# A change to a kernel

A Trainium2 kernel in raw Bass. Each change is traced through the code before it is run; then its result is given, and at the end why.

## The inputs

From the reference program:

~~~python
kernel_name = 'mk_sandwich_d1_jaxref_r8_fd2ae2'
~~~

The reference program's inputs, by name, type and shape:

~~~text
L0_attn_x: float32 [16, 512, 128]
L0_attn_Wq: float32 [128, 128]
L0_attn_bq: float32 [128]
L0_attn_Wk: float32 [128, 128]
L0_attn_bk: float32 [128]
L0_attn_Wv: float32 [128, 128]
L0_attn_bv: float32 [128]
L0_attn_Wp: float32 [128, 128]
L0_attn_bp: float32 [128]
L0_attn_rel_bias_table: float32 [32, 16]
L0_ffn_ln1_scale: float32 [128]
L0_ffn_ln1_shift: float32 [128]
L0_ffn_wq: float32 [128, 128]
L0_ffn_wk: float32 [128, 128]
L0_ffn_wv: float32 [128, 128]
L0_ffn_wo: float32 [128, 128]
L0_ffn_bo: float32 [128]
L0_ffn_ln2_scale: float32 [128]
L0_ffn_ln2_shift: float32 [128]
L0_ffn_gate_w: float32 [128, 8]
L0_ffn_w1: float32 [8, 128, 256]
L0_ffn_w2: float32 [8, 128, 256]
L0_ffn_w3: float32 [8, 256, 128]
~~~

## The kernel

This version passes the check below. Parts that the changes do not touch are left out, as marked.

~~~python
from contextlib import ExitStack
import numpy as np
import concourse.bass as bass
from concourse import mybir
F32 = mybir.dt.float32
BF16 = mybir.dt.bfloat16
U32 = mybir.dt.uint32
ALU = mybir.AluOpType
ACT = mybir.ActivationFunctionType
AX_X = mybir.AxisListType.X
B, T, C = 16, 512, 128
H = 16
D = C // H
P = 128
NT = T // P
PAIRS = H // 2
GROUPS = 4
# ... lines 18 to 24 left out
STACK = ROWS + MROWS
BUCKETS = 32
BAND = 384
NEAR = 2 * P
LOW, HIGH = 176, 240
MASKED = -1e30
EXPERTS, HID = 8, 256
HALVES = HID // P
VCOL = 16
NORMS = 6
RING = 3
PBUF = 3
# ... lines 37 to 130 stand in the diff
        key = (s[0], s[2]) if s[0] == "max" else s[0]
        count[key] = count.get(key, 0) + 1
# ... lines 133 to 140 left out
    spread = lambda x: np.broadcast_to(x[None, :, None, :], (2, D, PAIRS, T)).reshape(P, T)
# ... lines 142 to 149 left out
    eye = np.eye(P)
# ... lines 151 to 154 left out
    before = np.arange(EXPERTS)[None, :] < np.arange(EXPERTS)[:, None]
# ... lines 156 to 166 left out
def sandwich(nc, din, const, out):
    ctx = ExitStack()
    with ctx:
        def sb(name, shape, dt=F32):
            return ctx.enter_context(nc.sbuf_tensor(name, shape, dt))
# ... lines 172 to 184 left out
        h_sorted = [scratch(f"h_sorted{i}", [SORTED, C], F32) for i in range(2)]
        y_sorted = [scratch(f"y_sorted{i}", [SORTED, C], F32) for i in range(2)]
        cos_t, sin_t = sb("cos_t", [P, T]), sb("sin_t", [P, T])
        eye = sb("eye", [P, P])
# ... lines 189 to 192 left out
        table = sb("table", [BUCKETS + 1, H])
# ... lines 194 to 198 left out
        at = [sum(sizes[:i]) for i in range(5)]
        expert_ids = small[:, at[0]:at[1]].rearrange("p (t e) -> p t e", t=NT)
        thresholds = small[:, at[1]:at[2]].rearrange("p (e m) -> p e m", e=EXPERTS)
        before = small[:, at[2]:at[3]].rearrange("p (e f) -> p e f", e=EXPERTS)
# ... lines 203 to 206 left out
        wo = [sb(f"wo{i}", [P, C]) for i in range(2)]
        wq_rot, wk_rot = sb("wq_rot", [P, C]), sb("wk_rot", [P, C])
        bias_cols = sb("bias_cols", [P, 4])
        ln_cols = sb("ln_cols", [P, 4])
        bv_col = sb("bv_col", [P, 1])
        bo_row = [sb(f"bo_row{i}", [P, C]) for i in range(2)]
# ... lines 213 to 225 stand in the diff
        k_stack = [sb(f"k_stack{i}", [P, PAIRS, T], BF16) for i in range(2)]
        v_flat = [sb(f"v_aug{i}", [P, (NT * H + 1) * VCOL]) for i in range(2)]
# ... lines 228 to 235 left out
        ctxT = sb("ctxT", [P, GROUPS, T])
# ... lines 237 to 251 left out
        end = sb("end", [P, EXPERTS])
# ... lines 253 to 257 left out
        passed = sb("passed", [P, TILES, EXPERTS])
        tile_f = sb("tile_f", [P, TILES])
# ... lines 260 to 269 stand in the diff
        bias_half = [flat[:, H * NEAR:H * NEAR + PAIRS * HIGH].rearrange("p (r m) -> p r m", r=PAIRS),
                     ctxT[:, :, :].rearrange("p g n -> p (g n)")[:, 0:PAIRS * HIGH].rearrange("p (r m) -> p r m", r=PAIRS)]
# ... lines 272 to 280 stand in the diff
        consts_ready, stack_cleared, ones_set = sem("consts_ready"), sem("stack_cleared"), sem("ones_set")
        tiles_cleared, sorted_cleared = sem("tiles_cleared"), sem("sorted_cleared")
# ... lines 283 to 285 left out
        var_ready, normed_ready, normed_turned, hT_ready = (sem(n) for n in ("var_ready", "normed_ready", "normed_turned", "hT_ready"))
        k_proj, q_proj, v_proj, k_read, q_read, v_ready = (
            sem(n) for n in ("k_proj", "q_proj", "v_proj", "k_read", "q_read", "v_ready"))
        summed, rounded, rest_ready, split_done, bounced = (
            several(n) for n in ("summed", "rounded", "rest_ready", "split_done", "bounced"))
        stack_in, m_in = several("stack_in"), several("m_in")
# ... lines 292 to 294 left out
        values_done, ctxT_copied = sem("values_done"), sem("ctxT_copied")
# ... lines 296 to 298 left out
        gate_ready, gate_read, gap_ready, gap_exp_ready = (sem(n) for n in ("gate_ready", "gate_read", "gap_ready", "gap_exp_ready"))
        taken_ready, ranked, rank_read, placed, scattered = (
            sem(n) for n in ("taken_ready", "ranked", "rank_read", "placed", "scattered"))
        w_in, h_in, y_out = several("w_in", WBUF), several("h_in"), several("y_out")
        h_turned, hT_tile_ready, up_ready, tanh_ready, gated_ready, hidden_ready = (
            sem(n) for n in ("h_turned", "hT_tile_ready", "up_ready", "tanh_ready", "gated_ready", "hidden_ready"))
        down_done, y_copied, gathered = sem("down_done"), sem("y_copied"), sem("gathered")
        recalled, result_summed, stored = sem("recalled"), sem("result_summed"), sem("stored")
# ... lines 307 to 334 stand in the diff
            s = WHEN[b, l]
            return ATTENTIONS[s - 2] if s >= 2 else None
        with nc.Block() as block:
            @block.sync
            def _(sp):
# ... lines 340 to 406 left out
                def fetch_w(s, b, i):
# ... lines 408 to 412 left out
                    sp.dma_start(wbuf[:, n % WBUF, :], din["expert_weights"][bass.ds(e, 1), :, :].rearrange(
                        "e p n -> (e p) n")).then_inc(w_in[n % WBUF], 16)
                def fetch_h(s, b, c):
# ... lines 416 to 433 stand in the diff
                    sp.wait_ge(x1_spilled, 16 * (b + 1))
# ... lines 435 to 437 left out
                def store(s, b):
# ... lines 439 to 446 left out
                sp.wait_ge(stored, 16 * B)
            @block.tensor
# ... lines 449 to 458 stand in the diff
                    for i in range(2):
                        for half in range(2):
                            ins = transpose(slot[:, 0, NEAR * i + P * half:NEAR * i + P * half + P],
                                            bias_whole[:, h + i, P * (1 - half):P * (2 - half)], eye[:, :])
                    ins.then_inc(bias_turned, 1)
# ... lines 464 to 470 stand in the diff
                    pe.wait_ge(normed_ready, turn["norm", b, (0, 3, 4)[l]])
                    for t in range(NT):
                        ins = transpose(slot[:, 0, P * t:P * t + P], normed[l][:, t, :], eye[:, :])
                    ins.then_inc(normed_turned, 1)
                def project_k(s, slot, b, l):
# ... lines 476 to 485 left out
                def project_v(s, slot, b, l):
# ... lines 487 to 493 stand in the diff
                def rows(e, n=STACK):
# ... lines 495 to 520 left out
                def exp_piece(s, slot, b, l, g, n):
# ... lines 522 to 547 left out
                                             start=False, stop=(a == 1))
# ... lines 549 to 567 stand in the diff
                    pe.wait_ge(ctxT_copied, GROUPS * (WHEN[b, l] + 1))
# ... lines 569 to 589 left out
                def rank(s, slot, b):
# ... lines 591 to 596 left out
                               stop=(t == NT - 2))
# ... lines 598 to 630 stand in the diff
            @block.scalar
            def _(act):
                def load(dst, src, loaded):
                    act.dma_start(dst, src).then_inc(loaded, 16)
# ... lines 635 to 658 left out
                def clear_sorted():
# ... lines 660 to 678 stand in the diff
                        if b == 0 and l == 1:
                            act.wait_ge(rest_loaded, 16 * REST_LOADS)
                        col = 2 * (l - 1)
                        nc.scalar.activation(hT[l][:, :], slot[:, 0, :], ACT.Identity, bias=ln_cols[:, col + 1:col + 2],
                                             scale=ln_cols[:, col:col + 1]).then_inc(hT_ready, 1)
# ... lines 684 to 723 left out
                def exp_piece(s, slot, b, l, g, i):
# ... lines 725 to 733 left out
                    if pairs == 1:
                        src, dst = src[:, :, 0, :], dst[:, :, 0, :]
                    nc.scalar.activation(dst, src, ACT.Exp, scale=SCALE).then_inc(exp_done, 1)
                def values(s, b, l, g, kt):
                    if kt == NT - 1:
# ... lines 739 to 745 stand in the diff
                    nc.scalar.activation(ctx_ch[:, :], slot[:, 0, :], ACT.Copy).then_inc(ctx_copied, 1)
# ... lines 747 to 783 stand in the diff
                def step(ins):
# ... lines 785 to 808 left out
# ... lines 809 to 815 stand in the diff
                            pool.wait_ge(setup_step, 4)
                        else:
                            pool.wait_ge(normed_ready, turn["norm", b - 1, 2])
# ... lines 819 to 825 left out
                    if n == 2:
                        if b >= 1:
                            pool.wait_ge(y_read, turn["attended", b - 1, 1])
                        step(apply(u, x1, 2, 2))
# ... lines 830 to 837 stand in the diff
                        step(apply(result, result, 5, 5))
                        pool.wait_ge(recalled, 32 * (b + 1))
                        nc.gpsimd.tensor_tensor(result[:, :, :], result[:, :, :], x1_back[:, :, :], ALU.add).then_inc(normed_ready, 1)
# ... lines 841 to 865 left out
                def scatter(s, b, i):
# ... lines 867 to 874 left out
                    nc.gpsimd.indirect_dma_start(h_sorted[b % 2], bass.IndirectOffsetOnAxis(ap=rows_u[:, b, i:i + 1], axis=0),
                                                 normed[2][:, i % NT, :], None).then_inc(scattered, 16)
                def gather(s, b, i):
                    if i == 0:
                        for half in range(2):
# ... lines 880 to 885 stand in the diff
                for s in steps:
# ... lines 887 to 889 left out
            def _(dve):
# ... lines 891 to 895 left out
                nc.vector.memset(table[BUCKETS:BUCKETS + 1, :], MASKED).then_inc(setup_step, 1)
                dve.wait_ge(table_loaded, 48)
                nc.vector.tensor_tensor(table[0:BUCKETS, :], table[0:BUCKETS, :], table_far[:, :],
# ... lines 899 to 905 stand in the diff
# ... lines 906 to 945 left out
                def project_v(s, slot, b, l):
                    if b == 0 and l == 0:
                        nc.vector.tensor_copy(bv_wide, bv_col[:, 0:1].broadcast_to([P, C])).then_inc(bv_wide_ready, 1)
                        dve.wait_ge(rest_loaded, 16 * REST_LOADS)
                        nc.vector.tensor_copy(eye_bf[:, :], eye[:, :])
# ... lines 951 to 957 stand in the diff
# ... lines 958 to 998 left out
                def attended(s, slot, b, l):
                    dve.wait_ge(y_ready, turn[s])
                    src = slot[:, 0, :].rearrange("p (t c) -> p t c", t=NT)
# ... lines 1002 to 1008 stand in the diff
                        if b >= 1:
                            dve.wait_ge(normed_ready, turn["norm", b - 1, 4])
# ... lines 1011 to 1041 left out
                def put_in_place(s, b):
# ... lines 1043 to 1055 left out
                    nc.vector.tensor_reduce(tile_f[:, :], passed[:, :, :], AX_X, ALU.add)
# ... lines 1057 to 1074 stand in the diff
                    for k in range(2):
# ... lines 1076 to 1078 left out
                        step(ins)
# ... lines 1080 to 1089 stand in the diff
            "L0_ffn_ln2_shift", "L0_ffn_gate_w"]
# ... lines 1091 to 1104 left out
    up = np.concatenate([inputs["L0_ffn_w1"], inputs["L0_ffn_w2"]], axis=2)
    down = np.asarray(inputs["L0_ffn_w3"]).reshape(EXPERTS, HALVES, P, C).transpose(0, 2, 1, 3).reshape(EXPERTS, P, HALVES * C)
# ... lines 1107 to 1123 left out
~~~

## The check

Each version is built for the chip and then run in the instruction-level simulator with its race detector on. The run must end, and the outputs must be finite and agree with the reference within bounds. A version can fail by a data race, a semaphore race, a deadlock, NaN or inf, wrong values, a read of memory that it has not written, or a refusal by the build. The simulator fills memory that was never written with NaN and refuses most reads of bytes that still belong to an earlier tile.

## Change 1, to the kernel above

~~~diff
--- before.py
+++ after.py
@@ -37,94 +37,136 @@
 EBUF = 4
 NBUF = 2
 UNITS = EXPERTS * HALVES
+BANKS = 7
 TILE = P
 TILES = 2 * T // TILE + EXPERTS - 1
-CHUNK = 5
-CHUNKS = TILES // CHUNK
+CHUNK = 4
+CHUNKS = -(-TILES // CHUNK)
 SORTED = TILES * TILE
-WBUF = 3
+WBUF = 4
+HBUF = 3
 WCOLS = 2 * HID + HALVES * C
 MAX_PIECES = [(0, 0, 2), (1, 0, 2), (2, 0, 1), (2, 1, 1), (3, 0, 1), (3, 1, 1)]
 EXP_PIECES = [(0, 0, 1), (0, 1, 1), (1, 0, 1), (1, 1, 1), (2, 0, 2), (3, 0, 2)]
 PIECES = len(MAX_PIECES)
-VALUES_AFTER = {2: [(0, 0)], 4: [(0, 1)], 5: [(0, 2)], 0: [(1, 3)]}
-LAST_VALUES_AFTER = {3: [(0, 0)], 5: [(0, 1)], 0: [(1, 3)]}
+VALUES_AFTER = {4: [(0, 0), (0, 1)], 0: [(1, 2), (1, 3)]}
 SPLIT_AT, TURN_AT = 0, 2
 HEADS_MAXED = [0]
 for _, _, _n in MAX_PIECES:
     HEADS_MAXED.append(HEADS_MAXED[-1] + 2 * _n)
 ATTENTIONS = [(0, 0)] + [a for b in range(1, B) for a in ((b, 0), (b - 1, 1))] + [(B - 1, 1)]
 WHEN = {a: s for s, a in enumerate(ATTENTIONS)}
+END = len(ATTENTIONS)
+def near(b):
+    return WHEN[b, 1] - WHEN[b, 0] == 2
 def attention_steps():
     groups = [(b, l, g) for b, l in ATTENTIONS for g in range(GROUPS)]
-    first = [("max", *groups[0], i) for i in range(PIECES)] + [("split_max", *groups[0])]
-    first += [("max", *groups[1], i) for i in range(PIECES)]
-    first.insert(-3, ("turn_max", *groups[0]))
-    order = [(-0.1, s) for s in first]
-    for k in range(len(groups)):
+    order = []
+    def put(k, i, n, step):
+        order.append(((k + (i + n / 8) / PIECES) / GROUPS, step))
+    for k, (b, l, g) in enumerate(groups):
+        first = k - (2 if l == 1 and near(b) else 3)
         for i in range(PIECES):
-            steps = [("max", *groups[k + 2], i)] if k + 2 < len(groups) else []
-            if i == SPLIT_AT and k + 1 < len(groups):
-                steps.append(("split_max", *groups[k + 1]))
-            steps.append(("exp", *groups[k], i))
-            after = LAST_VALUES_AFTER if k + 1 == len(groups) else VALUES_AFTER
-            steps += [("values", *groups[k - back], kt) for back, kt in after.get(i, ()) if k >= back]
-            if i == TURN_AT and k + 1 < len(groups):
-                steps.append(("turn_max", *groups[k + 1]))
-            order += [((k + (i + n / len(steps)) / PIECES) / GROUPS, s) for n, s in enumerate(steps)]
-    end = len(ATTENTIONS)
-    return order + [(end, ("values", *groups[-1], kt)) for kt in (2, 3)]
+            put(first, i, 0, ("max", b, l, g, i))
+            put(k, i, 2, ("exp", b, l, g, i))
+            for n, (back, kt) in enumerate(VALUES_AFTER.get(i, ())):
+                put(k + back, i, 3 + n, ("values", b, l, g, kt))
+        put(first + 1, SPLIT_AT, 1, ("split_max", b, l, g))
+        put(first + 1, TURN_AT, 5, ("turn_max", b, l, g))
+    return order
 def spread(steps, first, last):
     return [(first + (last - first) * k / len(steps), s) for k, s in enumerate(steps) if s]
+BREAKS = (0, 2, 4)
+BREAK_KINDS = ("context", "context_back", "attended", "to_channels", "project_k", "project_q", "project_v", "gate", "rank",
+               "turn_h", "up", "down")
+def at_breaks(steps):
+    out, last = [], -1e9
+    for t, s in sorted(steps, key=lambda s: s[0]):
+        t = max(t, last + 1e-6)
+        if s[0] in BREAK_KINDS and 0 <= t < END:
+            breaks = [(k + (i + 0.8) / PIECES) / GROUPS for k in (int(t * GROUPS), int(t * GROUPS) + 1) for i in BREAKS]
+            before, after = [x for x in breaks if x <= t], [x for x in breaks if x > t]
+            if not (before and t - before[-1] < 1e-3):
+                t = after[0]
+        out.append((t, s))
+        last = t
+    return out
 def projection_steps(b, l):
     split = [("split", b, l, i, stage) for stage in range(3) for i in range(2)]
     return [("to_channels", b, l), ("project_k", b, l), ("project_q", b, l)] + split
 def output_steps(b, l):
     return [("context", b, l, 0), ("context", b, l, 1), ("context_back", b, l), ("attended", b, l)]
 def expert_steps(b, first, dt):
-    out = [(first + dt * n, ("tile", b, n)) for n in range(TILES + 2)]
-    out += [(first + dt * (max(i - 1, -1) + 0.3), ("fetch_w", b, i)) for i in range(TILES)]
-    out += [(first + dt * (CHUNK * max(c - 1, 0) + 0.1 if c > 1 else -1), ("fetch_h", b, c)) for c in range(CHUNKS)]
-    out += [(first + dt * (CHUNK * c + CHUNK + 1.9), ("put", b, c)) for c in range(CHUNKS)]
+    out = [(first + dt * (CHUNK * c - 1), ("turn_h", b, c)) for c in range(CHUNKS)]
+    for n in range(TILES):
+        out += [(first + dt * n, ("up", b, n)), (first + dt * (n + 0.3), ("mul", b, n))]
+        out += [(first + dt * (n + 1.4), ("down", b, n))]
     return out
+def fetch_steps(b, first, dt):
+    out = [(first + dt * (n - WBUF + 1.7 if n >= WBUF else -2.5), ("fetch_w", b, n)) for n in range(TILES)]
+    out += [(first + dt * (CHUNK * c - CHUNK - 0.5 if c >= 2 else -2.2), ("fetch_h", b, c)) for c in range(CHUNKS)]
+    return out + [(first + dt * (min(CHUNK * c + CHUNK, TILES) + 0.8), ("put", b, c)) for c in range(CHUNKS)]
+LAST = {11: (0.0, 0.85, 1.5, 2.97, 0.09, 4.6), 12: (0.0, 0.25, 0.8, 2.5, 0.085, 4.0), 13: (0.0, 0.25, 0.65, 2.05, 0.07, 3.35),
+        14: (0.0, 0.15, 0.4, 1.68, 0.027, 2.2), 15: (0.1, 0.15, 0.4, 1.7, 0.02, 2.2)}
 def batch_steps(b):
     s0, s1 = WHEN[b, 0], WHEN[b, 1]
     third = b == 2
-    out = [(s0 - (1.8 if third else 2.6), ("load", b))]
+    chains = [[(s0 - (1.69 if third else 2.6), ("load", b))]]
     if b == 0:
-        out += spread([("stats", b, 0), ("norm", b, 0)] + projection_steps(b, 0) + [("project_v", b, 0), ("stack_in", b, 0)], -2, -1)
-        out += [(-1, ("turn_bias", h)) for h in range(0, H, 2)] + [(-0.5, ("split_bias",))]
+        chains.append(spread([("stats", b, 0), ("norm", b, 0)] + projection_steps(b, 0)
+                             + [("project_v", b, 0), ("stack_in", b, 0)], -2, -1))
+        chains.append([(-1, ("turn_bias", h)) for h in range(0, H, 2)] + [(-0.8, ("split_bias",))])
     else:
-        out += spread([("stats", b, 0), None, ("norm", b, 0)], s0 - (1.72 if third else 2.1), s0 - (1.55 if third else 1.7))
-        out += spread(projection_steps(b, 0), s0 - (1.5 if third else 1.6), s0 - 1.1)
-        out += [(s0 - 0.95, ("stack_in", b, 0)), (s0 - 0.93, ("project_v", b, 0))]
-    near = s1 - s0 == 2
+        chains.append(spread([("stats", b, 0), None, ("norm", b, 0)], s0 - (1.6 if third else 1.85), s0 - (1.5 if third else 1.7))
+                      + spread(projection_steps(b, 0), s0 - (1.45 if third else 1.65), s0 - 1.1)
+                      + [(s0 - 0.99, ("stack_in", b, 0)), (s0 - 0.9, ("project_v", b, 0))])
     back = output_steps(b, 0) + [("stats", b, 1), ("norm", b, 1), ("spill", b, 0), ("stats", b, 2), ("norm", b, 3)]
-    out += spread(back, s0 + 1.045, s0 + (1.3 if near else 1.6))
-    out += spread(projection_steps(b, 1), s0 + (1.3 if near else 1.6), s0 + (1.46 if near else 2.0))
-    out += [(s1 - (0.54 if near else 0.95), ("stack_in", b, 1)), (s1 - (0.53 if near else 0.93), ("project_v", b, 1))]
-    out += [(s0 + 2.3, ("norm", b, 2))]
-    late = b >= B - 2
-    mix = output_steps(b, 1) + [("stats", b, 4), ("norm", b, 4), ("spill", b, 1), ("to_channels", b, 2), ("gate", b), None,
-                                ("weigh", b), ("rank", b), None, ("place", b)]
-    out += spread(mix, s1 + 1.045, s1 + (1.45 if late else 1.6))
-    t0 = s1 + (1.45 if late else 1.6)
-    out += spread([("scatter", b, i) for i in range(8)], t0, t0 + (0.2 if late else 0.4))
-    t1 = t0 + (0.3 if late else 0.5)
-    dt = 0.04 if late else 0.085
-    out += expert_steps(b, t1, dt)
-    t2 = t1 + dt * (TILES + 3)
-    out += [(t2 - 0.2, ("recall", b))]
-    out += spread([("gather", b, i) for i in range(8)] + [("finish", b), ("stats", b, 5), None, ("norm", b, 5), ("store", b)],
-                  t2, t2 + (0.4 if late else 0.6))
-    return out
+    if near(b):
+        chains.append(spread(back, s0 + 1.045, s0 + 1.22) + spread(projection_steps(b, 1), s0 + 1.22, s0 + 1.46)
+                      + [(s0 + 1.47, ("stack_in", b, 1)), (s0 + 1.475, ("project_v", b, 1))])
+    else:
+        chains.append(spread(back, s0 + 1.045, s0 + 1.6) + spread(projection_steps(b, 1), s0 + 1.62, s0 + 1.97)
+                      + [(s1 - 0.99, ("stack_in", b, 1)), (s1 - 0.9, ("project_v", b, 1))])
+    chains.append([(s0 + 2.3, ("norm", b, 2))])
+    out_at, mix_at, sort_at, tiles_at, dt, sum_at = LAST.get(b, (0.0, 0.85, 1.5, 3.3, 0.1, 5.1))
+    mix = [("stats", b, 4), ("norm", b, 4), ("spill", b, 1), ("to_channels", b, 2), None, ("gate", b), None, ("weigh", b), ("rank", b),
+           None, ("place", b)]
+    s1 += 1.045
+    tiles_at -= 0.045 + 1
+    sum_at -= 0.045 + 1
+    chains.append(spread(output_steps(b, 1), s1 + out_at, s1 + out_at + 0.2) + spread(mix, s1 + mix_at, s1 + sort_at - 0.02)
+                  + spread([("scatter", b, i) for i in range(2 * NT)], s1 + sort_at, s1 + min(sort_at + 0.5, tiles_at - 0.05)))
+    chains.append(expert_steps(b, s1 + tiles_at, dt))
+    chains.append(fetch_steps(b, s1 + tiles_at, dt))
+    chains.append([(s1 + sum_at - 0.1, ("recall", b))])
+    chains.append(spread([("gather", b, i) for i in range(2 * NT)], s1 + sum_at, s1 + sum_at + (0.5 if b < 13 else 0.1))
+                  + spread([("finish", b), ("stats", b, 5), None, ("norm", b, 5), None, ("store", b)],
+                           s1 + sum_at + (0.7 if b < 13 else 0.11), s1 + sum_at + (1.0 if b < 13 else 0.2)))
+    return [s for chain in chains for s in at_breaks(chain)]
 def every_step():
     steps = attention_steps() + [s for b in range(B) for s in batch_steps(b)]
     steps = [s for _, s in sorted(steps, key=lambda s: s[0])]
     steps.insert(steps.index(("load", 0)) + 1, ("band",))
     return steps
-RING_KINDS = ("max", "turn_max", "exp", "context", "context_back", "attended", "to_channels", "project_k", "project_q",
-              "project_v", "gate", "rank", "tile", "turn_bias")
+TWO_BANKS = ("max", "exp", "context", "rank")
+ONE_BANK = ("turn_max", "context_back", "attended", "to_channels", "project_v", "gate", "turn_h", "up", "down", "turn_bias")
+def banks_of(step):
+    if step[0] in ("project_k", "project_q"):
+        return 2 - step[2]
+    return 2 if step[0] in TWO_BANKS else 1 if step[0] in ONE_BANK else 0
+def placed_in_banks(steps):
+    pos = {s: i for i, s in enumerate(steps)}
+    free_at, user, out = [-1] * BANKS, [None] * BANKS, {}
+    for i, s in enumerate(steps):
+        n = banks_of(s)
+        if n:
+            free = sorted((k for k in range(BANKS) if free_at[k] < i), key=lambda k: free_at[k])
+            banks = sorted(free[:n])
+            assert len(banks) == n, s
+            out[s] = banks, [user[k] for k in banks if user[k]]
+            for k in banks:
+                free_at[k], user[k] = pos[("mul", *s[1:])] if s[0] == "up" else i, s
+    return out
 def numbered(steps):
     count, out = {}, {}
     for s in steps:
@@ -213,13 +255,15 @@
         gate_w = sb("gate_w", [P, EXPERTS])
         minus_half = sb("minus_half", [P, NT])
         x = [sb(f"x_{i}", [P, NT, C]) for i in range(2)]
-        x1, u, u2, branch = (sb(n, [P, NT, C]) for n in ("x1", "u", "u2", "branch"))
-        normed = [sb(f"normed{i}", [P, NT, C]) for i in range(3)]
+        x1, u, u2 = (sb(n, [P, NT, C]) for n in ("x1", "u", "u2"))
+        normed = [sb(f"normed{i}", [P, NT, C]) for i in range(2)]
+        normed.append(normed[0])
         stats_t = sb("stats_t", [P, NT, 6])
         mean_var = sb("mean_var", [P, NORMS, NT, 2])
         var_eps = sb("var_eps", [P, NORMS, NT])
         rstd = sb("rstd", [P, NORMS, NT])
-        hT = [sb(f"hT{i}", [P, T]) for i in range(3)]
+        hT = [sb(f"hT{i}", [P, T]) for i in range(2)]
+        hT.append(hT[1])
         qk_f, qk_rest = sb("qk_f", [P, 2, T]), sb("qk_rest", [P, 2, T])
         q_parts, k_parts = sb("q_parts", [P, 3, T], BF16), sb("k_parts", [P, 3, T], BF16)
         q_stack = [sb(f"q_stack{i}", [P, PAIRS, T], BF16) for i in range(2)]
@@ -260,10 +304,11 @@
         tile_expert = sb("tile_expert", [P, 2, TILES], U32)
         wbuf = sb("wbuf", [P, WBUF, WCOLS])
         h_tiles = sb("h_tiles", [P, 2, CHUNK, C])
-        hT_tile = sb("hT_tile", [P, 2, TILE])
-        gated, hidden = sb("gated", [P, 2, HALVES, TILE]), sb("hidden", [P, 2, HALVES, TILE])
+        hT_tile = sb("hT_tile", [P, 2, CHUNK * TILE])
+        gated, hidden = sb("gated", [P, HBUF, HALVES, TILE]), sb("hidden", [P, HBUF, HALVES, TILE])
         y_tiles = sb("y_tiles", [P, 2, CHUNK, C])
         y_rows = sb("y_rows", [P, 2, NT, C])
+        branch = y_rows[:, 0, :, :]
         result, x1_back = sb("result", [P, NT, C]), sb("x1_back", [P, NT, C])
         flat = probs[:, :, :, :].rearrange("p a b n -> p (a b n)")
         bias_whole = flat[:, 0:H * NEAR].rearrange("p (h m) -> p h m", h=H)
@@ -272,9 +317,9 @@
         onehot = x1[:, :, :].rearrange("p t c -> p (t c)")[0:BUCKETS + 1, 0:BAND]
         band = u2[:, :, :].rearrange("p t c -> p (t c)")[0:H, 0:BAND]
         consts_f = y_rows[:, :, :, :].rearrange("p k t c -> p (k t c)")
-        bv_wide = branch[:, 0, :]
-        ring = [ctx.enter_context(nc.psum_tensor(f"ring{i}", [P, 2, T], F32)) for i in range(RING)]
-        single = [ctx.enter_context(nc.psum_tensor(f"single{i}", [P, T], F32)) for i in range(2)]
+        bv_wide = normed[1][:, 0, :]
+        banks = ctx.enter_context(nc.psum_tensor("banks", [P, BANKS, T], F32))
+        single = ctx.enter_context(nc.psum_tensor("single", [P, T], F32))
         table_loaded, front_loaded, rest_loaded = (sem(n) for n in ("table_loaded", "front_loaded", "rest_loaded"))
         setup_step, setup_mm, bv_wide_ready, bv_mm = sem("setup_step"), sem("setup_mm"), sem("bv_wide_ready"), sem("bv_mm")
         bias_turned, bias_copied, bias_split = sem("bias_turned"), sem("bias_copied"), sem("bias_split")
@@ -307,28 +352,30 @@
         all_sems = range(min(s.num for s in sems), max(s.num for s in sems) + 1)
         steps = every_step()
         turn = numbered(steps)
-        uses = [s for s in steps if s[0] in RING_KINDS]
-        place = {s: i for i, s in enumerate(uses)}
+        place = {s: i for i, s in enumerate(steps)}
+        banked = placed_in_banks(steps)
         FRONT_LOADS, REST_LOADS = 10, 15
         def slot_of(step):
-            return ring[place[step] % RING]
+            had = banked[step][0]
+            return banks[:, had[0]:had[0] + 1, :] if len(had) == 1 else banks[:, had[0]:had[1] + 1:had[1] - had[0], :]
+        def latest(step, *kinds):
+            return next((turn[s] for s in reversed(steps[:place[step]]) if (s[0], *s[2:]) in kinds), 0)
         def heads(b, g, i):
             return (GROUPS * b + g) * NT * GH + HEADS_MAXED[i + 1]
-        def tile_count(b, n):
-            return TILES * b + n + 1
+        def tiles_to(chunk):
+            return TILES * (chunk // CHUNKS) + CHUNK * (chunk % CHUNKS)
+        def tiles_in(c):
+            return min(CHUNK, TILES - CHUNK * c)
         def consumed(step):
             kind, a = step[0], step[1:]
             if kind == "max":
                 b, l, g, i = a
                 return maxed[l], heads(b, g, i) if l == 0 else turn[step]
-            if kind == "tile":
-                b, n = a
-                if n == 0:
-                    return hT_tile_ready, tile_count(b, 0)
-                return (hidden_ready, tile_count(b, n - 1)) if n <= TILES else (y_copied, tile_count(b, TILES - 1))
+            if kind == "up":
+                return hidden_ready, turn[step]
             return {"turn_max": m_copied, "exp": exp_done, "context": ctx_ready, "context_back": ctx_copied, "attended": y_read,
                     "to_channels": hT_ready, "project_k": k_read, "project_q": q_read, "project_v": v_ready, "gate": gate_read,
-                    "rank": rank_read, "turn_bias": bias_copied}[kind], turn[step]
+                    "rank": rank_read, "turn_h": hT_tile_ready, "down": y_copied, "turn_bias": bias_copied}[kind], turn[step]
         def prob_index(b, l, g, kt):
             return NT * (GROUPS * WHEN[b, l] + g) + kt
         def older(b, l):
@@ -416,18 +463,18 @@
                     n = CHUNKS * b + c
                     sp.wait_ge(scattered, 16 * 2 * NT * (b + 1))
                     if n >= 2:
-                        sp.wait_ge(h_turned, CHUNK * (n - 1))
-                    sp.dma_start(h_tiles[:, n % 2, :, :], h_sorted[b % 2][CHUNK * TILE * c:CHUNK * TILE * (c + 1), :].rearrange(
-                        "(i p) c -> p i c", p=TILE)).then_inc(h_in[n % 2], 16)
+                        sp.wait_ge(h_turned, n - 1)
+                    rows = h_sorted[b % 2][CHUNK * TILE * c:TILE * (CHUNK * c + tiles_in(c)), :]
+                    sp.dma_start(h_tiles[:, n % 2, 0:tiles_in(c), :], rows.rearrange("(i p) c -> p i c", p=TILE)).then_inc(h_in[n % 2], 16)
                 def put(s, b, c):
                     n = CHUNKS * b + c
-                    sp.wait_ge(y_copied, CHUNK * (n + 1))
+                    sp.wait_ge(y_copied, tiles_to(n) + tiles_in(c))
                     if b == 0 and c == 0:
                         sp.wait_ge(sorted_cleared, 16 * 4 * CHUNKS)
                     if b >= 2:
                         sp.wait_ge(gathered, 16 * 2 * NT * (b - 1))
-                    sp.dma_start(y_sorted[b % 2][CHUNK * TILE * c:CHUNK * TILE * (c + 1), :].rearrange("(i p) c -> p i c", p=TILE),
-                                 y_tiles[:, n % 2, :, :]).then_inc(y_out[n % 2], 16)
+                    rows = y_sorted[b % 2][CHUNK * TILE * c:TILE * (CHUNK * c + tiles_in(c)), :]
+                    sp.dma_start(rows.rearrange("(i p) c -> p i c", p=TILE), y_tiles[:, n % 2, 0:tiles_in(c), :]).then_inc(y_out[n % 2], 16)
                 def recall(s, b):
                     if b >= 1:
                         sp.wait_ge(stored, 16 * b)
@@ -449,10 +496,9 @@
             def _(pe):
                 mm, transpose = nc.tensor.matmul, nc.tensor.transpose
                 def claim(step):
-                    i = place[step]
-                    if i >= RING:
-                        pe.wait_ge(*consumed(uses[i - RING]))
-                    return ring[i % RING]
+                    for user in banked[step][1]:
+                        pe.wait_ge(*consumed(user))
+                    return slot_of(step)
                 def turn_bias(s, slot, h):
                     if h == 0:
                         pe.wait_ge(band_read, 16)
@@ -464,7 +510,7 @@
                 def to_channels(s, slot, b, l):
                     if b == 0 and l == 0:
                         pe.wait_ge(setup_step, 3)
-                        mm(single[0][0:H, 0:BAND], table[:, :], onehot, start=True, stop=True).then_inc(setup_mm, 1)
+                        mm(single[0:H, 0:BAND], table[:, :], onehot, start=True, stop=True).then_inc(setup_mm, 1)
                         pe.wait_ge(front_loaded, 16 * FRONT_LOADS)
                     if b == 0 and l == 1:
                         pe.wait_ge(consts_ready, 1)
@@ -487,7 +533,8 @@
                     if b == 0 and l == 0:
                         pe.wait_ge(rest_loaded, 16 * REST_LOADS)
                         pe.wait_ge(bv_wide_ready, 1)
-                        mm(single[1][:, 0:C], bv_wide, wo[0][:, :], start=True, stop=True).then_inc(bv_mm, 1)
+                        pe.wait_ge(setup_step, 4)
+                        mm(single[:, BAND:BAND + C], bv_wide, wo[0][:, :], start=True, stop=True).then_inc(bv_mm, 1)
                     for t in range(NT):
                         ins = mm(slot[:, 0, P * t:P * t + P], hT[l][:, P * t:P * t + P], wv[l][:, :], start=True, stop=True)
                     ins.then_inc(v_proj, 1)
@@ -549,19 +596,18 @@
                     ins.then_inc(exp_scores, 1)
                 def values(s, b, l, g, kt):
                     group = GROUPS * WHEN[b, l] + g
-                    acc = single[group % 2]
                     pe.wait_ge(exp_done, turn["exp", b, l, g, {0: 1, 1: 3, 2: 4, 3: 5}[kt]])
                     if kt == 0:
                         if group == 0:
                             pe.wait_ge(ones_set, 1)
-                        if group >= 2:
-                            pe.wait_ge(ctxT_copied, group - 1)
+                        if group >= 1:
+                            pe.wait_ge(ctxT_copied, group)
                     if g == 0 and kt == 0:
                         pe.wait_ge(v_ready, turn["project_v", b, l])
                     queries = T - P * kt
                     for j in range(GH):
                         at = VCOL * (H * kt + GH * g + j)
-                        ins = mm(acc[32 * j:32 * j + 2 * VCOL, P * kt:T], v_flat[WHEN[b, l] % 2][:, at:at + 2 * VCOL],
+                        ins = mm(single[32 * j:32 * j + 2 * VCOL, P * kt:T], v_flat[WHEN[b, l] % 2][:, at:at + 2 * VCOL],
                                  probs[:, prob_index(b, l, g, kt) % PBUF, j, 0:queries], start=(kt == 0), stop=(kt == NT - 1))
                     ins.then_inc(values_done, 1)
                 def context(s, slot, b, l, k):
@@ -598,33 +644,34 @@
                     for t in range(NT):
                         ins = mm(slot[:, 1, 0:EXPERTS], counting[:, 1, :], taken[:, t, :], start=(t == 0), stop=(t == NT - 1))
                     ins.then_inc(ranked, 1)
-                def tile(s, slot, b, n):
-                    if n >= 2:
-                        i = TILES * b + n - 2
-                        pe.wait_ge(hidden_ready, i + 1)
-                        for k in range(HALVES):
-                            col = 2 * HID + C * k
-                            ins = mm(slot[:, 1, TILE:TILE + C], hidden[:, i % 2, k, :], wbuf[:, i % WBUF, col:col + C],
-                                     start=(k == 0), stop=(k == HALVES - 1))
-                        ins.then_inc(down_done, 1)
-                    if n < TILES:
-                        chunk = CHUNKS * b + n // CHUNK
-                        pe.wait_ge(h_in[chunk % 2], 16 * (chunk // 2 + 1))
-                        transpose(slot[:, 1, 0:TILE], h_tiles[:, chunk % 2, n % CHUNK, :], eye[:, :]).then_inc(h_turned, 1)
-                    if 1 <= n <= TILES:
-                        i = TILES * b + n - 1
-                        pe.wait_ge(w_in[i % WBUF], 16 * (i // WBUF + 1))
-                        pe.wait_ge(hT_tile_ready, i + 1)
-                        for k in range(2 * HALVES):
-                            ins = mm(slot[:, 0, TILE * k:TILE * k + TILE], wbuf[:, i % WBUF, P * k:P * k + P], hT_tile[:, i % 2, :],
-                                     start=True, stop=True)
-                        ins.then_inc(up_ready, 1)
+                def turn_h(s, slot, b, c):
+                    chunk = turn[s] - 1
+                    pe.wait_ge(h_in[chunk % 2], 16 * (chunk // 2 + 1))
+                    for k in range(tiles_in(c)):
+                        ins = transpose(slot[:, 0, TILE * k:TILE * k + TILE], h_tiles[:, chunk % 2, k, :], eye[:, :])
+                    ins.then_inc(h_turned, 1)
+                def up(s, slot, b, n):
+                    i, chunk = turn[s] - 1, CHUNKS * b + n // CHUNK
+                    pe.wait_ge(w_in[i % WBUF], 16 * (i // WBUF + 1))
+                    pe.wait_ge(hT_tile_ready, chunk + 1)
+                    for k in range(2 * HALVES):
+                        ins = mm(slot[:, 0, TILE * k:TILE * k + TILE], wbuf[:, i % WBUF, P * k:P * k + P],
+                                 hT_tile[:, chunk % 2, TILE * (n % CHUNK):TILE * (n % CHUNK + 1)], start=True, stop=True)
+                    ins.then_inc(up_ready, 1)
+                def down(s, slot, b, n):
+                    i = turn[s] - 1
+                    pe.wait_ge(hidden_ready, i + 1)
+                    for k in range(HALVES):
+                        col = 2 * HID + C * k
+                        ins = mm(slot[:, 0, 0:C], hidden[:, i % HBUF, k, :], wbuf[:, i % WBUF, col:col + C], start=(k == 0),
+                                 stop=(k == HALVES - 1))
+                    ins.then_inc(down_done, 1)
                 parts = {"to_channels": to_channels, "project_k": project_k, "project_q": project_q, "project_v": project_v,
                          "max": max_piece, "turn_max": turn_max, "exp": exp_piece, "values": values, "context": context,
                          "context_back": context_back, "attended": attended, "gate": gate, "turn_bias": turn_bias,
-                         "rank": rank, "tile": tile}
+                         "rank": rank, "turn_h": turn_h, "up": up, "down": down}
                 for s in steps:
-                    if s[0] in RING_KINDS:
+                    if s in banked:
                         parts[s[0]](s, claim(s), *s[1:])
                     elif s[0] in parts:
                         parts[s[0]](s, *s[1:])
@@ -660,19 +707,19 @@
                     act.wait_ge(tiles_cleared, 1)
                     for rows in (*h_sorted, *y_sorted):
                         for c in range(CHUNKS):
-                            act.dma_start(rows[CHUNK * TILE * c:CHUNK * TILE * (c + 1), :].rearrange("(p i) c -> p i c", p=TILE),
-                                          y_tiles[:, 0, :, :]).then_inc(sorted_cleared, 16)
+                            part = rows[CHUNK * TILE * c:TILE * (CHUNK * c + tiles_in(c)), :]
+                            act.dma_start(part.rearrange("(p i) c -> p i c", p=TILE),
+                                          y_tiles[:, 0, 0:tiles_in(c), :]).then_inc(sorted_cleared, 16)
                 def turn_bias(s, slot, h):
                     act.wait_ge(bias_turned, turn[s])
                     nc.scalar.activation(bias_qk[:, h:h + 2, :].rearrange("p h m -> p (h m)"), slot[:, 0, :],
                                          ACT.Copy).then_inc(bias_copied, 1)
                 def to_channels(s, slot, b, l):
                     act.wait_ge(normed_turned, turn[s])
-                    if b >= 1:
-                        if l < 2:
-                            act.wait_ge(v_proj, turn["project_v", b - 1, l])
-                        else:
-                            act.wait_ge(gate_ready, b)
+                    if latest(s, ("project_v", min(l, 1))):
+                        act.wait_ge(v_proj, latest(s, ("project_v", min(l, 1))))
+                    if l >= 1 and latest(s, ("gate",)):
+                        act.wait_ge(gate_ready, latest(s, ("gate",)))
                     if l == 0:
                         nc.scalar.activation(hT[0][:, :], slot[:, 0, :], ACT.Copy).then_inc(hT_ready, 1)
                     else:
@@ -739,7 +786,7 @@
                         act.wait_ge(values_done, turn[s])
                         if g == 0 and WHEN[b, l] > 0:
                             act.wait_ge(ctx_turned, 2 * WHEN[b, l])
-                        nc.scalar.activation(ctxT[:, g, :], single[(GROUPS * WHEN[b, l] + g) % 2][:, :],
+                        nc.scalar.activation(ctxT[:, g, :], single[:, :],
                                              ACT.Copy).then_inc(ctxT_copied, 1)
                 def context_back(s, slot, b, l):
                     act.wait_ge(ctx_back, turn[s])
@@ -747,37 +794,35 @@
                 def gate(s, slot, b):
                     act.wait_ge(gap_ready, b + 1)
                     nc.scalar.activation(gap_exp[:, :], gap[:, :], ACT.Exp).then_inc(gap_exp_ready, 1)
-                def tile(s, slot, b, n):
-                    if n < TILES:
-                        i = TILES * b + n
-                        act.wait_ge(h_turned, i + 1)
-                        if i >= 2:
-                            act.wait_ge(up_ready, i - 1)
-                        nc.scalar.activation(hT_tile[:, i % 2, :], slot[:, 1, 0:TILE], ACT.Identity, bias=ln_cols[:, 3:4],
-                                             scale=ln_cols[:, 2:3]).then_inc(hT_tile_ready, 1)
-                    if n >= 2:
-                        i = TILES * b + n - 2
-                        chunk = i // CHUNK
-                        act.wait_ge(down_done, i + 1)
-                        if chunk >= 2 and i % CHUNK == 0:
-                            act.wait_ge(y_out[chunk % 2], 16 * (chunk // 2))
-                        if i == 0:
-                            act.wait_ge(sorted_cleared, 16 * 4 * CHUNKS)
-                        nc.scalar.activation(y_tiles[:, chunk % 2, i % CHUNK, :], slot[:, 1, TILE:TILE + C],
-                                             ACT.Copy).then_inc(y_copied, 1)
-                    if 1 <= n <= TILES:
-                        i = TILES * b + n - 1
-                        act.wait_ge(up_ready, i + 1)
-                        if i >= 2:
-                            act.wait_ge(hidden_ready, i - 1)
-                        nc.scalar.activation(gated[:, i % 2, :, :].rearrange("p a n -> p (a n)"), slot[:, 0, 0:HALVES * TILE],
-                                             ACT.Tanh, scale=0.5).then_inc(tanh_ready, 1)
+                def turn_h(s, slot, b, c):
+                    chunk = turn[s] - 1
+                    act.wait_ge(h_turned, chunk + 1)
+                    if chunk >= 2:
+                        act.wait_ge(up_ready, tiles_to(chunk - 1))
+                    n = TILE * tiles_in(c)
+                    nc.scalar.activation(hT_tile[:, chunk % 2, 0:n], slot[:, 0, 0:n], ACT.Identity, bias=ln_cols[:, 3:4],
+                                         scale=ln_cols[:, 2:3]).then_inc(hT_tile_ready, 1)
+                def up(s, slot, b, n):
+                    i = turn[s] - 1
+                    act.wait_ge(up_ready, i + 1)
+                    if i >= HBUF:
+                        act.wait_ge(hidden_ready, i - HBUF + 1)
+                    nc.scalar.activation(gated[:, i % HBUF, :, :].rearrange("p a n -> p (a n)"), slot[:, 0, 0:HALVES * TILE],
+                                         ACT.Tanh, scale=0.5).then_inc(tanh_ready, 1)
+                def down(s, slot, b, n):
+                    i, chunk = turn[s] - 1, CHUNKS * b + n // CHUNK
+                    act.wait_ge(down_done, i + 1)
+                    if chunk >= 2 and n % CHUNK == 0:
+                        act.wait_ge(y_out[chunk % 2], 16 * (chunk // 2))
+                    if i == 0:
+                        act.wait_ge(sorted_cleared, 16 * 4 * CHUNKS)
+                    nc.scalar.activation(y_tiles[:, chunk % 2, n % CHUNK, :], slot[:, 0, 0:C], ACT.Copy).then_inc(y_copied, 1)
                 parts = {"to_channels": to_channels, "project_k": project_k, "project_q": project_q, "project_v": project_v,
                          "split": split, "turn_max": turn_max, "exp": exp_piece, "values": values, "context_back": context_back,
-                         "gate": gate, "tile": tile, "turn_bias": turn_bias}
+                         "gate": gate, "turn_h": turn_h, "up": up, "down": down, "turn_bias": turn_bias}
                 for s in steps:
                     if s[0] in parts:
-                        parts[s[0]](s, *([slot_of(s)] if s[0] in RING_KINDS else []), *s[1:])
+                        parts[s[0]](s, *([slot_of(s)] if s in banked else []), *s[1:])
             @block.gpsimd
             def _(pool):
                 steps_done = [0]
@@ -809,7 +854,10 @@
                 def norm(s, b, n):
                     if n == 0:
                         if b >= 1:
-                            pool.wait_ge(normed_turned, turn["to_channels", b - 1, 0])
+                            pool.wait_ge(normed_turned, latest(s, ("to_channels", 0), ("to_channels", 2)))
+                        done = sum(t[0] == "scatter" for t in steps[:place[s]])
+                        if done:
+                            pool.wait_ge(scattered, 16 * done)
                         apply(normed[0], x[b % 2], 0, 0).then_inc(normed_ready, 1)
                     if n == 1:
                         if b == 0:
@@ -830,8 +878,8 @@
                         nc.gpsimd.tensor_tensor(u[:, :, :], u[:, :, :], bo_row[1][:, :].unsqueeze(1).broadcast_to([P, NT, C]),
                                                 ALU.add).then_inc(normed_ready, 1)
                     if n == 4:
+                        pool.wait_ge(normed_turned, latest(s, ("to_channels", 0), ("to_channels", 2)))
                         if b >= 1:
-                            pool.wait_ge(normed_turned, turn["to_channels", b - 1, 2])
                             pool.wait_ge(scattered, 16 * 2 * NT * b)
                         apply(normed[2], u2, 4, 4).then_inc(normed_ready, 1)
                     if n == 5:
@@ -880,6 +928,7 @@
                             pool.wait_ge(y_out[half], 16 * ((CHUNKS * (b + 1) + 1 - half) // 2))
                         if b >= 1:
                             pool.wait_ge(result_summed, b)
+                        pool.wait_ge(normed_ready, latest(s, ("norm", 1)))
                     nc.gpsimd.indirect_dma_start(y_rows[:, i // NT, i % NT, :], None, y_sorted[b % 2],
                                                  bass.IndirectOffsetOnAxis(ap=rows_u[:, b, i:i + 1], axis=0)).then_inc(gathered, 16)
                 parts = {"stats": stats, "norm": norm, "split": split, "split_max": split_max, "scatter": scatter, "gather": gather}
@@ -899,7 +948,7 @@
                                         ALU.subtract).then_inc(setup_step, 1)
                 def band_out(s):
                     dve.wait_ge(setup_mm, 1)
-                    nc.vector.tensor_copy(band, single[0][0:H, 0:BAND]).then_inc(setup_step, 1)
+                    nc.vector.tensor_copy(band, single[0:H, 0:BAND]).then_inc(setup_step, 1)
                 def split_bias(s):
                     dve.wait_ge(half_read, 64)
                     n = 0
@@ -951,7 +1000,7 @@
                         nc.vector.tensor_copy(halves_bf[:, :, :, :].rearrange("p v a n -> p (v a n)"), consts_f[:, 0:6 * P])
                         nc.vector.tensor_copy(counting[:, :, :].rearrange("p v n -> p (v n)"), consts_f[:, 6 * P:8 * P])
                         dve.wait_ge(bv_mm, 1)
-                        nc.vector.tensor_tensor(bo_row[0][:, :], bo_row[0][:, :], single[1][:, 0:C], ALU.add).then_inc(consts_ready, 1)
+                        nc.vector.tensor_tensor(bo_row[0][:, :], bo_row[0][:, :], single[:, BAND:BAND + C], ALU.add).then_inc(consts_ready, 1)
                 def max_piece(s, slot, b, l, g, n):
                     tile, pair0, pairs = MAX_PIECES[n]
                     keys = P * (tile + 1)
@@ -1002,7 +1051,7 @@
                     if l == 0:
                         if b >= 1:
                             dve.wait_ge(normed_ready, turn["norm", b - 1, 1])
-                        nc.vector.tensor_tensor(branch[:, :, :], src, bo_row[0][:, :].unsqueeze(1).broadcast_to([P, NT, C]),
+                        nc.vector.tensor_tensor(branch, src, bo_row[0][:, :].unsqueeze(1).broadcast_to([P, NT, C]),
                                                 ALU.add).then_inc(y_read, 1)
                     else:
                         dve.wait_ge(normed_ready, turn["norm", b, 2])
@@ -1057,18 +1106,17 @@
                     step(nc.vector.tensor_reduce(row_f[:, :, :], row_picked[:, :, :, :], AX_X, ALU.add))
                     nc.vector.tensor_scalar(tile_expert[:, b % 2, :], tile_f[:, :], float(EXPERTS - 1), None, ALU.min)
                     nc.vector.tensor_copy(rows_u[:, b, :], row_f[:, :, :].rearrange("p k t -> p (k t)")).then_inc(placed, 1)
-                def tile(s, slot, b, n):
-                    if 1 <= n <= TILES:
-                        i = TILES * b + n - 1
-                        dve.wait_ge(tanh_ready, i + 1)
-                        both = gated[:, i % 2, :, :].rearrange("p a n -> p (a n)")
-                        nc.vector.scalar_tensor_tensor(both, both, 1.0, slot[:, 0, 0:HALVES * TILE], ALU.add,
-                                                       ALU.mult).then_inc(gated_ready, 1)
-                        dve.wait_ge(gated_ready, i + 1)
-                        if i >= 2:
-                            dve.wait_ge(down_done, i - 1)
-                        nc.vector.tensor_tensor(hidden[:, i % 2, :, :].rearrange("p a n -> p (a n)"), both,
-                                                slot[:, 0, HALVES * TILE:2 * HALVES * TILE], ALU.mult).then_inc(hidden_ready, 1)
+                def mul(s, b, n):
+                    i, slot = turn[s] - 1, slot_of(("up", b, n))
+                    dve.wait_ge(tanh_ready, i + 1)
+                    both = gated[:, i % HBUF, :, :].rearrange("p a n -> p (a n)")
+                    nc.vector.scalar_tensor_tensor(both, both, 1.0, slot[:, 0, 0:HALVES * TILE], ALU.add,
+                                                   ALU.mult).then_inc(gated_ready, 1)
+                    dve.wait_ge(gated_ready, i + 1)
+                    if i >= HBUF:
+                        dve.wait_ge(down_done, i - HBUF + 1)
+                    nc.vector.tensor_tensor(hidden[:, i % HBUF, :, :].rearrange("p a n -> p (a n)"), both,
+                                            slot[:, 0, HALVES * TILE:2 * HALVES * TILE], ALU.mult).then_inc(hidden_ready, 1)
                 def finish(s, b):
                     dve.wait_ge(gathered, 16 * 2 * NT * (b + 1))
                     dve.wait_ge(recalled, 32 * (b + 1))
@@ -1080,10 +1128,10 @@
                     dve.engine_nop().then_inc(result_summed, 1)
                 parts = {"band": band_out, "split_bias": split_bias, "stats": stats, "project_k": project_k, "project_q": project_q,
                          "project_v": project_v, "max": max_piece, "context": context, "attended": attended, "gate": gate,
-                         "weigh": weigh, "rank": rank, "place": put_in_place, "tile": tile, "finish": finish}
+                         "weigh": weigh, "rank": rank, "place": put_in_place, "mul": mul, "finish": finish}
                 for s in steps:
                     if s[0] in parts:
-                        parts[s[0]](s, *([slot_of(s)] if s[0] in RING_KINDS else []), *s[1:])
+                        parts[s[0]](s, *([slot_of(s)] if s in banked else []), *s[1:])
         nc.all_engine_barrier(sems_to_clear=all_sems)
 AS_GIVEN = ["L0_attn_x", "L0_attn_Wv", "L0_attn_bv", "L0_attn_Wp", "L0_attn_bp", "L0_attn_rel_bias_table",
             "L0_ffn_ln1_scale", "L0_ffn_ln1_shift", "L0_ffn_wv", "L0_ffn_wo", "L0_ffn_bo", "L0_ffn_ln2_scale",
~~~

### Trace

1. Hunks in order.
- Constants and schedule: `BANKS`, `CHUNK = 4`, `WBUF = 4`, `HBUF`, new step times, `at_breaks`, `LAST`, `placed_in_banks`.
- Buffers: `normed[2]` becomes `normed[0]`, `hT[2]` becomes `hT[1]`, `branch` becomes `y_rows[:, 0, :, :]`, `bv_wide` moves into `normed[1]`. PSUM becomes `banks` (7) and `single` (1).
- Claims: `claim` waits for the last users of its banks. `latest` and `tiles_to` are added.
- SP: `fetch_h` and `put` take partial chunks.
- PE, ACT, DVE: `tile` is split into `turn_h`, `up`, `mul`, `down`. `values` uses one accumulator.
- Pool: new waits in `norm` 0, `norm` 4 and `gather`.

2. Counts. TILES = 2*512/128 + 7 = 15, so CHUNKS = 4 with 4, 4, 4, 3 tiles. `tiles_to(5)` = 15 + 4 = 19, consistent with `y_copied` counting tiles. `gather` waits for `(CHUNKS * (b + 1) + 1 - half) // 2`: for b=0 this is 2 and 2 chunks per half, matching four puts. `sorted_cleared` counts 4*CHUNKS = 16 DMAs, as issued.

3. PSUM. Seven banks plus one `single` bank of 2 KiB give eight banks, all of PSUM. Is a bank reused too early? `placed_in_banks` holds an `up` bank to its `mul` position, and `claim` waits for `hidden_ready`, the last DVE read. A two-bank slot steps by `had[1] - had[0]` in the free dimension, which is legal. `single` is rewritten after `ctxT_copied >= group`, so group 1 waits for copy 1. That closes the accumulator. In setup `single[:, BAND:BAND + C]` spans columns 384 to 511, and `setup_step` 4 follows the DVE band copy, so PE does not write that bank during the copy.

4. The hidden ring. Tile 3 rewrites `gated[:, 0]` after `hidden_ready >= 1` and `hidden[:, 0]` after `down_done >= 1`. Both are the last readers. `hT_tile` chunk 2 waits for `up_ready >= tiles_to(1) = 4`, the four tiles of chunk 0. These close.

5. Attention times. `ATTENTIONS` gives WHEN[b,0] = 2b-1 for b >= 1, WHEN[b,1] = 2b+2 for b <= 14, and WHEN[15,1] = 31. So WHEN[12,1] = 26, WHEN[15,0] = 29, and `near(15)` holds (31-29 = 2).

6. `hT[2]` is `hT[1]`. Can `to_channels(b', 2)` land between `to_channels(b, 1)` and `project_v(b, 1)`? In the middle batches the latter window runs from about 2b+0.62 to 2b+1.1, and `to_channels(b', 2)` falls at even .117. For b'=12 it comes after 27.4, outside 26.62 to 27.1. For b=15 the window is 30.22 to about 30.5, while b'=13 lands near 29.4 and b'=14 after 31.2. Inside these orders the `project_v` and `gate_ready` waits cover the readers.

7. `normed[2]` is `normed[0]`. Writers are `norm(b,0)` and `norm(b,4)`. Readers are the PE turns and the scatters. Middle batches: `norm(b,0)` is at 2b-1-1.85+0.1 = 2b-2.75, an odd number plus .25, and its turn is at odd .367. `norm(b',4)` is at 2b'+2+1.895+0.63/11, odd .952. Its scatters run from even .545 to odd .045. They interleave cleanly, and `norm` 0 waits for every scatter before it.

8. The same for b'=12, where `LAST` gives mix_at 0.25 and sort_at 0.8. The mix starts at 27.045+0.25 = 27.295 and ends at 27.825 over 11 entries. `norm(12,4)` is entry 1: 27.295 + 0.53/11 = 27.343. For b=15, `norm(15,0)` is at 29-1.75 = 27.25, and `to_channels(15,0)` starts at 27.35. It is snapped to a break: breaks in that quarter are 27.283, 27.367 and 27.45, so it goes to 27.367. The order is `norm(15,0)`, `norm(12,4)`, `to_channels(15,0)`.

9. Does a wait protect the middle step? `pool.wait_ge(normed_turned, latest(s, ("to_channels", 0), ("to_channels", 2)))` looks only at steps before `norm(12,4)`. `to_channels(15,0)` is later, so its turn is not included. The other wait is for scatters of batches up to 11. Pool therefore goes on to `apply(normed[2], u2, 4, 4)`, writing all of `normed[0]`. PE waits only for `normed_ready` at the turn of `norm(15,0)`, then transposes `normed[l][:, t, :]`. Nothing orders the PE read before the Pool overwrite, nor the overwrite before the read. This is an unordered pair, and in-order Pool issue cannot protect PE.

10. `branch` is `y_rows[:, 0]`. Does an `attended(b,0)` to `norm(b,1)` interval cross a gather to finish interval? Middle batches: gathers start at 2b'+7.1 and finish is at 2b'+7.8, while `attended(b,0)` is near 2b+0.28 and `norm(b,1)` at 2b+0.35. They are disjoint.

11. For b'=12, sum_at = 4.0. Gathers start at 26+4.0 = 30.0 and step by 0.0625, and finish is at 30.7. `near(15)` puts the back chain at 30.045 to 30.22. `context(15,0,0)` snaps to 30.117, and `context_back` and `attended(15,0)` follow it by microseconds of schedule unit. `norm(15,1)` is at 30.142. So gathers 0 and 1 come before `attended(15,0)`, gather 2 (30.125) between it and `norm(15,1)`, and gather 3 and finish afterwards.

12. `attended` with l == 0 waits for `y_ready` and `normed_ready` at `turn["norm", 14, 1]`. Neither mentions `gathered`. `gather` waits for `latest(s, ("norm", 1))` only when i == 0, which is norm 1 of batch 14. The last DVE wait on `gathered` in the printed order is `finish(11)`, at 29.3, with 16*8*12. The DVE write of `branch` and the DMA writes of `y_rows[:, 0, 0:2]` are unordered. Per the Trainium skill's DMA page, the landing of a DMA is known only from its full completion count, so Pool issue order gives nothing here. Even with lucky timing, `finish(12)` would sum overwritten rows.

13. Could an earlier stop hide these? The bank assertion at build needs a full count over all steps. No printed line shows seven banks short: two-bank steps free at once in step order, and only `up` banks are held past their step. The left-out lines of `scatter` and `load` do not add a wait to `norm` 4 or `attended`, whose changed parts are printed. `bv_wide` in `normed[1]` is read by PE before `bv_mm`, and `norm(0,3)` comes after `attended(0,0)` in the chain of dependencies.

14. Weighing. The first fault met is the overwrite of `normed[0]` at 27.343 before the turn of batch 15. The overlap of `branch` with the gather of batch 12 follows near 30.1. Both are missing orderings between engines or a DMA, and both follow from the compressed `LAST` times together with the new aliases. The forecast is that the race detector reports a data race. Wrong values would be the next form.

Verdict before the run: it fails with a data race (chance of passing: 6 in 100).

### Result

The version failed with a data race.

~~~text
RaceCondition: Single-core race (core 0)
WRITE(normed0) without proper synchronization with prior op READ(normed0) which is PE instruction #17020, but this WRITE is only synchronized with PE instructions through #16977.
Prior Instruction I-28095 :  PE Matmult wait:S[normed_ready]>=79 out=[dt.float32@banks_set+1536:[[3584, 128], [1, 128]]] in=[dt.float32@eye_set:[[128, 128], [1, 128]], dt.float32@normed0_set:[[512, 128], [1, 128]]] start_tensor_calc=True stop_tensor_calc=True is_transpose=True tile_size=(128, 128) tile_position=(0, 0) 
Current Instruction I-40244 :  PL TensorScalarPtr wait:S[scattered]>=1536 out=[dt.float32@normed0_set:[[512, 128], [1, 128]]] in=[dt.float32@u2_set:[[512, 128], [1, 128]], dt.float32@mean_var_set+32:[[48, 128], [1, 1]], dt.float32@rstd_set+16:[[24, 128], [1, 1]]] op0=AluOpType.subtract reverse0=False op1=AluOpType.mult reverse1=False apply_transpose=False is_tensor_scalar_addr=False is_scalar_tensor_tensor=False is_tensor_tensor_scan=False negate_second_output=False 
~~~

## Trying a fix

Step 9 found it: `normed_ready` 79 is `norm(15,0)`, `scattered` 1536 is `norm(12,4)`, writing `normed0` before `to_channels(15,0)`. A wait on earlier turns cannot help, so the order must change: `mix_at` 0.35. Step 12's overlap goes too, with `sum_at` 4.2. Only batch 12 collides.

~~~diff
--- before.py
+++ after.py
@@ -107,5 +107,5 @@
     out += [(first + dt * (CHUNK * c - CHUNK - 0.5 if c >= 2 else -2.2), ("fetch_h", b, c)) for c in range(CHUNKS)]
     return out + [(first + dt * (min(CHUNK * c + CHUNK, TILES) + 0.8), ("put", b, c)) for c in range(CHUNKS)]
-LAST = {11: (0.0, 0.85, 1.5, 2.97, 0.09, 4.6), 12: (0.0, 0.25, 0.8, 2.5, 0.085, 4.0), 13: (0.0, 0.25, 0.65, 2.05, 0.07, 3.35),
+LAST = {11: (0.0, 0.85, 1.5, 2.97, 0.09, 4.6), 12: (0.0, 0.35, 0.8, 2.5, 0.085, 4.2), 13: (0.0, 0.25, 0.65, 2.05, 0.07, 3.35),
         14: (0.0, 0.15, 0.4, 1.68, 0.027, 2.2), 15: (0.1, 0.15, 0.4, 1.7, 0.02, 2.2)}
 def batch_steps(b):
~~~

`norm(12,4)` moves to 27.434, after the turn at 27.367, so `latest` includes that turn. `gather(12,0)` moves to 30.2, after `norm(15,1)` at 30.142, and its wait covers that norm. `store(12)` at 31.15 stays before `recall(13)` at 31.25. `to_channels(12,2)` and `gate(12)` at 27.533 and 27.617 miss the other `hT[1]` windows. Bank placement shifts slightly. Left-out waits or a later hidden fault remain the risk. Chance of passing: 83 in 100.

The patched version gave wrong values.

~~~text
output 0 (16, 512, 128): relative error 5.103e-02 (under 2e-2 is asked for); farthest at (15, 86, 19): -1.7497869729995728 for 0.8341786861419678
~~~

### A second try, on top of the first

The first fault is gone; the run now ends, and another fault that it hid shows in batch 15. `at_breaks` sorts the joined output and mix lists by time. For batch 15, `out_at` 0.1 puts `attended(15,1)` at 32.045 + 0.1 + 0.15 = 32.295, but `mix_at` 0.15 puts `stats(15,4)` at 32.195 and `norm(15,4)` at 32.216. The norm thus reads `u2` of batch 14 and feeds the gate and experts. PE turns that norm before its own `attended`, so the overwrite of `u2` is likely ordered and no race shows. The `LAST` entry for 15 set this off. A repair must put the mix after `attended`, which only a schedule change does. Batch 14 has both at 31.195, equal up to rounding, so it moves as well.

~~~diff
--- before.py
+++ after.py
@@ -108,5 +108,5 @@
     return out + [(first + dt * (min(CHUNK * c + CHUNK, TILES) + 0.8), ("put", b, c)) for c in range(CHUNKS)]
 LAST = {11: (0.0, 0.85, 1.5, 2.97, 0.09, 4.6), 12: (0.0, 0.35, 0.8, 2.5, 0.085, 4.2), 13: (0.0, 0.25, 0.65, 2.05, 0.07, 3.35),
-        14: (0.0, 0.15, 0.4, 1.68, 0.027, 2.2), 15: (0.1, 0.15, 0.4, 1.7, 0.02, 2.2)}
+        14: (0.0, 0.16, 0.4, 1.68, 0.027, 2.2), 15: (0.1, 0.3, 0.4, 1.7, 0.02, 2.2)}
 def batch_steps(b):
     s0, s1 = WHEN[b, 0], WHEN[b, 1]
~~~

`stats(15,4)` moves to 32.345, after `attended(15,1)` at 32.295, and `place(15)` lands near 32.418, before the first scatter at 32.445. In batch 14 the stats go to 31.205, while gate and rank keep their break at 31.367. Past `END` nothing is snapped. `norm(15,4)` now falls just before `norm(14,5)`, on other buffers. A small buffer in left-out lines, reused too early in another batch, would still show as wrong values. Chance of passing: 84 in 100.

The patched version passed the check.

The run confirms both schedule moves together; the patched version was not run on a chip. The patch cures the order faults, and gives up some of batch 12's early mix and gather and batch 15's early mix. The wait in `norm` 4 still misses readers placed later, and `attended` still has no wait for `gathered`. The batch 14 shift and the gather move were not tested alone. The first try's "the order must change" is too strong: a buffer of its own for `normed[2]` would also end the overwrite, if SBUF has room for it, and so would a wait in `norm(12,4)` for the later turn of batch 15, provided that nothing PE has to do before that turn needs `norm(12,4)` or what Pool issues behind it. The second try rests in part on left-out lines: `norm` 4 is printed reading `u2`, but the write of `u2` in `attended` with l == 1 and the body of `stats` are not printed. The place of the farthest error, in batch 15, and the pass after the move agree with it.

## Why change 1 failed

The deciding rule comes from the code and the message: an overwrite must be ordered after every reader of the previous contents, and a wait built from `steps[:place[step]]` covers only readers placed earlier. Before the change `normed[2]` was a buffer of its own, so norm 4 could run between norm 0 and its turn.

The wrong values follow another rule: where both steps run on one engine, a step that consumes a result has to stand after the step that produces it, since each engine issues in step order. Semaphores can make such a pair free of races and still leave the old contents to be read. Before the change, output and mix were entries of one `spread` list, so `attended` always came before `stats` 4. The change gave them separate spans that overlap in batch 15, and sorting by time interleaved them.

The Trainium skill's overview calls unsynchronized engine access to one memory a real hazard. On a chip, PE could therefore transpose batch 12's normalized rows in place of batch 15's (not run).

The trace in hindsight. Steps 8 and 9 decided the reported race. Step 11's number for `norm(15,1)` holds: `back` has nine entries, and 30.045 + 0.175*5/9 = 30.142, after gather 2 at 30.125. Step 10's "near 2b+0.35" for `norm(b,1)` holds too: 2b + 0.045 + 0.555*5/9 = 2b+0.353, and the intervals are disjoint. The `branch` overlap in step 12 follows from the code but was not reported. The patched version lacks it: batch 12's gathers start at 30.2, after `norm(15,1)`. The trace did not compare the output and mix spans of `LAST` for batch 15, where the wrong values arose. The result settles step 13's build doubt, since the program ran.

To carry over. When two buffers are merged and the schedule times move, list writers and readers of the shared buffer in computed order, and check that a wait built from earlier steps does not miss a reader scheduled after the overwrite. When lists of steps are joined and sorted by time, check also that each producer still comes before its consumer.
